# Re-planned step schedule for a DLRM tower kernel: gather transposes spread through the one-hot phase, Gram steps split by half, and the MLP split into three stages

A Trainium2 kernel in raw Bass, reviewed for correctness before it was run.

## The reference

~~~python
import numpy as np
import jax
import jax.numpy as jnp
def _softmax(x, axis=-1):
    return jax.nn.softmax(x, axis=axis)
def _gelu(x):
    return jax.nn.gelu(x, approximate=True)
def _silu(x):
    return jax.nn.silu(x)
def _sigmoid(x):
    return jax.nn.sigmoid(x)
def _layernorm(x, axis=-1, eps=1e-05):
    m = jnp.mean(x, axis=axis, keepdims=True)
    v = jnp.var(x, axis=axis, keepdims=True)
    return (x - m) / jnp.sqrt(v + eps)
def _scatter_add(tgt, idx, src, axis=0):
    return tgt.at[idx].add(src)
def _segment_sum(src, seg, n):
    return jax.ops.segment_sum(src, seg, n)
kernel_name = 'mk_dlrm_tower_d1_rec_r8_812003'
def setup_inputs(seed: int=0):
    np.random.seed(seed)
    _w = jnp.asarray
    def _rec_inputs():
        import jax
        import jax.numpy as jnp
        _tk = jax.random.key(seed)
        ids = jnp.stack([jax.random.randint(jax.random.fold_in(_tk, 200 + f), (512,), 0, v, jnp.int32) for f, v in enumerate([1000, 1000, 12500, 125000, 1000, 1250, 12500, 1000, 12500, 12500, 1250, 12500, 1000, 1250, 1250, 1000, 1000, 12500, 12500, 1250, 1250, 12500, 1250, 1000, 1000, 1250])], axis=1)
        tbl_0 = 0.05 * jax.random.normal(jax.random.fold_in(_tk, 500 + 0), (1000, 128), jnp.float32)
        tbl_1 = 0.05 * jax.random.normal(jax.random.fold_in(_tk, 500 + 1), (1000, 128), jnp.float32)
        tbl_2 = 0.05 * jax.random.normal(jax.random.fold_in(_tk, 500 + 2), (12500, 128), jnp.float32)
        tbl_3 = 0.05 * jax.random.normal(jax.random.fold_in(_tk, 500 + 3), (125000, 128), jnp.float32)
        tbl_4 = 0.05 * jax.random.normal(jax.random.fold_in(_tk, 500 + 4), (1000, 128), jnp.float32)
        tbl_5 = 0.05 * jax.random.normal(jax.random.fold_in(_tk, 500 + 5), (1250, 128), jnp.float32)
        tbl_6 = 0.05 * jax.random.normal(jax.random.fold_in(_tk, 500 + 6), (12500, 128), jnp.float32)
        tbl_7 = 0.05 * jax.random.normal(jax.random.fold_in(_tk, 500 + 7), (1000, 128), jnp.float32)
        tbl_8 = 0.05 * jax.random.normal(jax.random.fold_in(_tk, 500 + 8), (12500, 128), jnp.float32)
        tbl_9 = 0.05 * jax.random.normal(jax.random.fold_in(_tk, 500 + 9), (12500, 128), jnp.float32)
        tbl_10 = 0.05 * jax.random.normal(jax.random.fold_in(_tk, 500 + 10), (1250, 128), jnp.float32)
        tbl_11 = 0.05 * jax.random.normal(jax.random.fold_in(_tk, 500 + 11), (12500, 128), jnp.float32)
        tbl_12 = 0.05 * jax.random.normal(jax.random.fold_in(_tk, 500 + 12), (1000, 128), jnp.float32)
        tbl_13 = 0.05 * jax.random.normal(jax.random.fold_in(_tk, 500 + 13), (1250, 128), jnp.float32)
        tbl_14 = 0.05 * jax.random.normal(jax.random.fold_in(_tk, 500 + 14), (1250, 128), jnp.float32)
        tbl_15 = 0.05 * jax.random.normal(jax.random.fold_in(_tk, 500 + 15), (1000, 128), jnp.float32)
        tbl_16 = 0.05 * jax.random.normal(jax.random.fold_in(_tk, 500 + 16), (1000, 128), jnp.float32)
        tbl_17 = 0.05 * jax.random.normal(jax.random.fold_in(_tk, 500 + 17), (12500, 128), jnp.float32)
        tbl_18 = 0.05 * jax.random.normal(jax.random.fold_in(_tk, 500 + 18), (12500, 128), jnp.float32)
        tbl_19 = 0.05 * jax.random.normal(jax.random.fold_in(_tk, 500 + 19), (1250, 128), jnp.float32)
        tbl_20 = 0.05 * jax.random.normal(jax.random.fold_in(_tk, 500 + 20), (1250, 128), jnp.float32)
        tbl_21 = 0.05 * jax.random.normal(jax.random.fold_in(_tk, 500 + 21), (12500, 128), jnp.float32)
        tbl_22 = 0.05 * jax.random.normal(jax.random.fold_in(_tk, 500 + 22), (1250, 128), jnp.float32)
        tbl_23 = 0.05 * jax.random.normal(jax.random.fold_in(_tk, 500 + 23), (1000, 128), jnp.float32)
        tbl_24 = 0.05 * jax.random.normal(jax.random.fold_in(_tk, 500 + 24), (1000, 128), jnp.float32)
        tbl_25 = 0.05 * jax.random.normal(jax.random.fold_in(_tk, 500 + 25), (1250, 128), jnp.float32)
        _rk = jax.random.fold_in(_tk, 7)
        r_dense_features = 7.22013e-05 + 1.00017 * jax.random.normal(jax.random.fold_in(_rk, 101), (512, 128), jnp.float32)
        W_top1 = 0.0456912 * jax.random.normal(jax.random.fold_in(_tk, 801), (479, 512), jnp.float32)
        W_top2 = 0.0441942 * jax.random.normal(jax.random.fold_in(_tk, 802), (512, 256), jnp.float32)
        W_top3 = 0.0625 * jax.random.normal(jax.random.fold_in(_tk, 803), (256, 1), jnp.float32)
        b_top1 = jnp.zeros((512,), jnp.float32)
        b_top2 = jnp.zeros((256,), jnp.float32)
        return (r_dense_features, ids, tbl_0, tbl_1, tbl_2, tbl_3, tbl_4, tbl_5, tbl_6, tbl_7, tbl_8, tbl_9, tbl_10, tbl_11, tbl_12, tbl_13, tbl_14, tbl_15, tbl_16, tbl_17, tbl_18, tbl_19, tbl_20, tbl_21, tbl_22, tbl_23, tbl_24, tbl_25, W_top1, b_top1, W_top2, b_top2, W_top3)
    r_dense_features, ids, tbl_0, tbl_1, tbl_2, tbl_3, tbl_4, tbl_5, tbl_6, tbl_7, tbl_8, tbl_9, tbl_10, tbl_11, tbl_12, tbl_13, tbl_14, tbl_15, tbl_16, tbl_17, tbl_18, tbl_19, tbl_20, tbl_21, tbl_22, tbl_23, tbl_24, tbl_25, W_top1, b_top1, W_top2, b_top2, W_top3 = _rec_inputs()
    def _L0_rec_setup():
        import jax, jax.numpy as jnp
        import numpy as np
        FEATURE_NUM = 27
        key = jax.random.key(seed)
        k1, k2 = jax.random.split(key)
        B, N, D = (8192, FEATURE_NUM - 1, 128)
        dense_features = jax.random.normal(k1, (B, D), dtype=jnp.float32)
        sparse_features = jax.random.normal(k2, (B, N, D), dtype=jnp.float32)
        return {'dense_features': dense_features, 'sparse_features': sparse_features}
    _L0_rec_all = _L0_rec_setup()
    _L0_rec_in = {k: v for k, v in _L0_rec_all.items() if k in ()}
    del _L0_rec_all
    return {'r_dense_features': r_dense_features, 'ids': ids, 'tbl_0': tbl_0, 'tbl_1': tbl_1, 'tbl_2': tbl_2, 'tbl_3': tbl_3, 'tbl_4': tbl_4, 'tbl_5': tbl_5, 'tbl_6': tbl_6, 'tbl_7': tbl_7, 'tbl_8': tbl_8, 'tbl_9': tbl_9, 'tbl_10': tbl_10, 'tbl_11': tbl_11, 'tbl_12': tbl_12, 'tbl_13': tbl_13, 'tbl_14': tbl_14, 'tbl_15': tbl_15, 'tbl_16': tbl_16, 'tbl_17': tbl_17, 'tbl_18': tbl_18, 'tbl_19': tbl_19, 'tbl_20': tbl_20, 'tbl_21': tbl_21, 'tbl_22': tbl_22, 'tbl_23': tbl_23, 'tbl_24': tbl_24, 'tbl_25': tbl_25, 'W_top1': W_top1, 'b_top1': b_top1, 'W_top2': W_top2, 'b_top2': b_top2, 'W_top3': W_top3}
def reference(r_dense_features, ids, tbl_0, tbl_1, tbl_2, tbl_3, tbl_4, tbl_5, tbl_6, tbl_7, tbl_8, tbl_9, tbl_10, tbl_11, tbl_12, tbl_13, tbl_14, tbl_15, tbl_16, tbl_17, tbl_18, tbl_19, tbl_20, tbl_21, tbl_22, tbl_23, tbl_24, tbl_25, W_top1, b_top1, W_top2, b_top2, W_top3):
    import jax
    import jax.numpy as jnp
    def _L0_rec_ref(dense_features, sparse_features):
        import jax, jax.numpy as jnp
        import numpy as np
        FEATURE_NUM = 27
        combined = jnp.concatenate([dense_features[:, None, :], sparse_features], axis=1)
        interactions = jnp.einsum('bfd,bgd->bfg', combined, combined)
        iu, ju = jnp.triu_indices(FEATURE_NUM, k=1)
        return interactions[:, iu, ju]
    e = jnp.stack([tbl_0[ids[:, 0]], tbl_1[ids[:, 1]], tbl_2[ids[:, 2]], tbl_3[ids[:, 3]], tbl_4[ids[:, 4]], tbl_5[ids[:, 5]], tbl_6[ids[:, 6]], tbl_7[ids[:, 7]], tbl_8[ids[:, 8]], tbl_9[ids[:, 9]], tbl_10[ids[:, 10]], tbl_11[ids[:, 11]], tbl_12[ids[:, 12]], tbl_13[ids[:, 13]], tbl_14[ids[:, 14]], tbl_15[ids[:, 15]], tbl_16[ids[:, 16]], tbl_17[ids[:, 17]], tbl_18[ids[:, 18]], tbl_19[ids[:, 19]], tbl_20[ids[:, 20]], tbl_21[ids[:, 21]], tbl_22[ids[:, 22]], tbl_23[ids[:, 23]], tbl_24[ids[:, 24]], tbl_25[ids[:, 25]]], axis=1)
    z = _L0_rec_ref(r_dense_features, e)
    z = z.reshape(z.shape[0], -1)
    h = jnp.concatenate([z, r_dense_features], axis=1)
    h = jnp.maximum(h @ W_top1 + b_top1, 0.0)
    h = jnp.maximum(h @ W_top2 + b_top2, 0.0)
    y = h @ W_top3
    return y
_drawn_inputs = setup_inputs
def setup_inputs(seed=0):
    import zlib
    import numpy as np
    out = dict(_drawn_inputs(seed))
    spreads = {'b_top1': (0.0, 0.1), 'b_top2': (0.0, 0.1)}
    factors = {}
    for name, (base, spread) in spreads.items():
        noise = np.random.default_rng([zlib.crc32(name.encode()), seed]).standard_normal(out[name].shape)
        drawn = base * np.exp(spread * noise) if base else spread * noise
        out[name] = jnp.asarray(drawn.astype(out[name].dtype))
    for name, factor in factors.items():
        out[name] = (out[name] * factor).astype(out[name].dtype)
    return out
~~~

## The kernel before

This version passed the check below.

~~~python
import concourse.bass as bass
from concourse import mybir
from contextlib import ExitStack
P = 128
D = 128
TILES = 4
NF = 27
SLOTS = (NF - 1) // 2
NPAIR = NF * SLOTS
ZC = 3
ZP = NPAIR // ZC
H1, H2 = 512, 256
N1, N2 = H1 // P, H2 // P
QUADS = 4
QG = P // QUADS
HALVES = 2
GH = QG // HALVES
TR = 125
ROWS = [1000, 1000, 12500, 125000, 1000, 1250, 12500, 1000, 12500, 12500, 1250, 12500, 1000, 1250,
        1250, 1000, 1000, 12500, 12500, 1250, 1250, 12500, 1250, 1000, 1000, 1250]
N_ONEHOT = 9
ONEHOT = sorted(range(len(ROWS)), key=lambda f: ROWS[f])[:N_ONEHOT]
GATHERED = [f for f in range(len(ROWS)) if f not in ONEHOT]
ORDER = [0] + [1 + f for f in ONEHOT + GATHERED]
GRP = 4
GROUPS = [GATHERED[i:i + GRP] for i in range(0, len(GATHERED), GRP)]
KMAX = max(ROWS[f] for f in ONEHOT) // TR
KH = KMAX // 2
TB = 3
RING = 2
OHB = 4
C_ID = 0
C_ROW = C_ID + P
C_NEG = C_ROW + 18
C_FAR = C_NEG + 18
C_LAST = C_FAR + SLOTS
C_END = C_LAST + SLOTS
def row_at(k, row, base):
    at = base + (0 if k == 8 else 8) + row
    return slice(at, at + 1)
def partner(k, i):
    if i == k:
        return NF - 1
    return k if k < i <= k + SLOTS else k + SLOTS
def build(nc, dense, ids, ids_rows, tables, consts, w1z, w1d, b1, w2, b2, w3, z_dram, out):
    f32, f32r, i32 = mybir.dt.float32, mybir.dt.float32r, mybir.dt.int32
    ALU, ACT = mybir.AluOpType, mybir.ActivationFunctionType
    steps, early = [("dense",)], N_ONEHOT - len(GROUPS)
    for j in range(N_ONEHOT):
        steps.append(("onehot", j))
        if j >= early:
            steps.append(("group", 0, j - early))
    steps.append(("gram", 0))
    for t in range(1, TILES):
        steps += [("group", t, g) for g in range(len(GROUPS))] + [("gram", t), ("mlp", t - 1)]
    steps.append(("mlp", TILES - 1))
    moves = [s for s in steps if s[0] in ("dense", "onehot", "group")]
    by_dve = [n for n, s in enumerate(moves) if s[0] == "group" and s[2] % 2 == 0]
    with ExitStack() as ctx:
        def sb(name, shape, dt=f32):
            return ctx.enter_context(nc.sbuf_tensor(name, shape, dt))
        def sem(name):
            return ctx.enter_context(nc.semaphore(name))
        ids_sb = sb("ids_sb", [P, TILES, len(ROWS)], i32)
        const_sb = sb("const_sb", [P, C_END])
        dense_sb = sb("dense_sb", [P, TILES, D])
        dense_t = sb("dense_t", [D, TILES, P])
        emb = sb("emb", [P, TILES, len(GATHERED), D])
        cols = sb("cols", [D, TILES, P, NF])
        ids_row = sb("ids_row", [P, TB, TILES * P], i32)
        table = sb("table", [TR, TB, KMAX, D])
        table_hi = sb("table_hi", [TR, 2, KMAX, D], f32r)
        table_lo = sb("table_lo", [TR, 2, KMAX, D], f32r)
        onehot = sb("onehot", [TR, OHB, KH, TILES * P], f32r)
        distance = sb("distance", [TR, 2, TILES * P])
        z = sb("z", [P, 2, SLOTS, QG])
        zt = sb("zt", [P, 2, ZC, P])
        w1z_sb = sb("w1z_sb", [P, ZC, H1])
        w1d_sb = sb("w1d_sb", [D, H1])
        w2_sb = sb("w2_sb", [P, N1, H2])
        b2_sb = sb("b2_sb", [P, N2])
        w3_sb = sb("w3_sb", [P, N2])
        h1 = sb("h1", [P, N1, P])
        h2 = sb("h2", [P, N2, P])
        y_sb = sb("y_sb", [P, TILES])
        def bank(name):
            return ctx.enter_context(nc.psum_tensor(name, [P, 512], f32))
        ring = [bank(f"ring{i}") for i in range(RING)]
        gram = [bank(f"gram{i}") for i in range(HALVES)]
        h1_ps = [bank(f"h1_ps{i}") for i in range(2)]
        h2_ps = [bank(f"h2_ps{i}") for i in range(N2)]
        ident = const_sb[:, C_ID:C_ID + P]
        s_ids, s_const, s_dense, s_w1, s_w2 = map(sem, ("s_ids", "s_const", "s_dense", "s_w1", "s_w2"))
        s_gather = [[sem(f"s_gather{t}_{g}") for g in range(len(GROUPS))] for t in range(TILES)]
        s_table = [sem(f"s_table{i}") for i in range(TB)]
        s_idrow = [sem(f"s_idrow{i}") for i in range(TB)]
        s_hi, s_lo, s_oh = sem("s_hi"), sem("s_lo"), sem("s_oh")
        s_dist, s_oha = sem("s_dist"), sem("s_oha")
        s_ohused = sem("s_ohused")
        s_full = sem("s_full")
        s_act, s_dve = sem("s_act"), sem("s_dve")
        s_clear = sem("s_clear")
        s_ones = sem("s_ones")
        s_gram = sem("s_gram")
        s_near, s_far, s_z = sem("s_near"), sem("s_far"), sem("s_z")
        s_store = [sem(f"s_store{i}") for i in range(2)]
        s_zt = [sem(f"s_zt{i}") for i in range(2)]
        s_h1m, s_h1 = sem("s_h1m"), sem("s_h1")
        s_h1d = sem("s_h1d")
        s_h2m, s_h2, s_h2d = sem("s_h2m"), sem("s_h2"), sem("s_h2d")
        s_ym, s_y, s_out = sem("s_ym"), sem("s_y"), sem("s_out")
        def empties(n):
            if n in by_dve:
                return s_dve, by_dve.index(n) + 1
            return s_act, n + 1 - len([m for m in by_dve if m < n])
        def filled(n):
            if moves[n][0] == "onehot":
                return s_ohused, 2 * (moves[n][1] + 1)
            return s_full, len([m for m in moves[:n + 1] if m[0] != "onehot"])
        def ktiles(j):
            return ROWS[ONEHOT[j]] // TR
        def column_out(n):
            s = moves[n]
            if s[0] == "group":
                at = 1 + N_ONEHOT + GRP * s[2]
                return cols[:, s[1], :, at:at + len(GROUPS[s[2]])].rearrange("d p f -> d f p")
            return cols[:, :, :, 0 if s[0] == "dense" else 1 + s[1]]
        def column_in(n):
            s = moves[n]
            if s[0] == "group":
                k = len(GROUPS[s[2]])
                return ring[n % RING][:, 0:k * P].rearrange("d (f p) -> d f p", p=P)
            return ring[n % RING][:, :].rearrange("d (t p) -> d t p", p=P)
        def z_rows(t):
            return z_dram[t].rearrange("(k i) (q g) -> q i k g", i=NF, q=QUADS)
        block = ctx.enter_context(nc.Block())
        @block.sync
        def _(sp):
            def load_table(j):
                k = ktiles(j)
                if j >= TB:
                    sp.wait_ge(s_lo, j - TB + 1)
                    sp.wait_ge(s_oh, 2 * (j - TB + 1))
                    sp.wait_ge(s_oha, 2 * (j - TB + 1))
                sp.dma_start(ids_row[:, j % TB, :],
                             ids_rows[ONEHOT[j]:ONEHOT[j] + 1, :].to_broadcast([P, TILES * P])
                             ).then_inc(s_idrow[j % TB], 16)
                rows = tables[ONEHOT[j]].rearrange("(p k) d -> p k d", k=k)
                for a, b in ((0, TR // 16 * 16), (TR // 16 * 16, TR)):
                    sp.dma_start(table[a:b, j % TB, 0:k, :], rows[a:b]).then_inc(s_table[j % TB], 16)
            for j in range(N_ONEHOT // 2):
                load_table(j)
            sp.dma_start(w1z_sb[0:ZP, :, :], w1z).then_inc(s_w1, 16)
            sp.dma_start(w1z_sb[ZP:ZP + 1, 0, :], b1).then_inc(s_w1, 16)
            sp.dma_start(w1d_sb[:], w1d).then_inc(s_w1, 16)
            sp.dma_start(w2_sb[:], w2.rearrange("(k p) n -> p k n", p=P)).then_inc(s_w2, 16)
            sp.dma_start(b2_sb[:], b2).then_inc(s_w2, 16)
            sp.dma_start(w3_sb[:], w3).then_inc(s_w2, 16)
            for j in range(N_ONEHOT // 2, N_ONEHOT):
                load_table(j)
            sp.wait_ge(s_ones, 1)
            for t in range(TILES):
                sp.wait_ge(s_z, HALVES * (t + 1))
                for q in (range(QUADS) if t < TILES - 1 else range(QUADS // 2)):
                    sp.dma_start(z_rows(t)[q], z[32 * q:32 * q + NF, t % 2]).then_inc(s_store[t % 2], 16)
                sp.wait_ge(s_store[t % 2], 16 * QUADS * (t // 2 + 1))
                if t >= 2:
                    sp.wait_ge(s_h1m, 2 * (t - 1))
                sp.dma_start(zt[0:ZP, t % 2], z_dram[t].rearrange("(c p) b -> p c b", p=ZP)
                             ).then_inc(s_zt[t % 2], 16)
            sp.wait_ge(s_y, TILES)
            sp.dma_start(out.rearrange("(p t) o -> p (t o)", t=TILES), y_sb[:]).then_inc(s_out, 16)
            sp.wait_ge(s_out, 16)
        @block.gpsimd
        def _(pool):
            pool.wait_ge(s_ids, 16)
            for t in range(TILES):
                for n, f in enumerate(GATHERED):
                    nc.gpsimd.indirect_dma_start(
                        emb[:, t, n, :], None, tables[f],
                        bass.IndirectOffsetOnAxis(ap=ids_sb[:, t, f:f + 1], axis=0),
                    ).then_inc(s_gather[t][n // GRP], 16)
        @block.tensor
        def _(pe):
            n = 0
            def claim():
                if n >= RING:
                    pe.wait_ge(*empties(n - RING))
            pe.wait_ge(s_const, 16)
            for s in steps:
                if s[0] == "dense":
                    pe.wait_ge(s_dense, 16)
                    for t in range(TILES):
                        last = nc.tensor.transpose(ring[0][:, t * P:(t + 1) * P], dense_sb[:, t, :], ident)
                    last.then_inc(s_full, 1)
                    n += 1
                elif s[0] == "onehot":
                    j, k = s[1], ktiles(s[1])
                    claim()
                    pe.wait_ge(s_hi, j + 1)
                    pe.wait_ge(s_lo, j + 1)
                    for half in range(2):
                        pe.wait_ge(s_oh, 2 * j + half + 1)
                        for c in range(k // 2):
                            if c == k // 2 - 1:
                                pe.wait_ge(s_oha, 2 * j + half + 1)
                            row = half * (k // 2) + c
                            for part in (table_hi, table_lo):
                                last = nc.tensor.matmul(
                                    ring[n % RING][:, :], part[:, j % 2, row, :],
                                    onehot[:, (2 * j + half) % OHB, c, :],
                                    start=(row == 0 and part is table_hi),
                                    stop=(row == k - 1 and part is table_lo))
                        if half == 0:
                            last.then_inc(s_ohused, 1)
                    last.then_inc(s_ohused, 1)
                    n += 1
                elif s[0] == "group":
                    _, t, g = s
                    claim()
                    pe.wait_ge(s_gather[t][g], 16 * len(GROUPS[g]))
                    for i in range(len(GROUPS[g])):
                        last = nc.tensor.transpose(ring[n % RING][:, i * P:(i + 1) * P],
                                                   emb[:, t, GRP * g + i, :], ident)
                    last.then_inc(s_full, 1)
                    n += 1
                elif s[0] == "gram":
                    t = s[1]
                    at = max(m for m in range(len(moves)) if moves[m][:2] == ("group", t))
                    for engine in (True, False):
                        pe.wait_ge(*empties(max(m for m in range(at + 1) if (m in by_dve) == engine)))
                    if t == 0:
                        pe.wait_ge(s_clear, 1)
                    for half in range(HALVES):
                        if t:
                            pe.wait_ge(s_z, HALVES * (t - 1) + half + 1)
                        for g in range(GH):
                            for q in range(QUADS):
                                x = cols[:, t, QG * q + GH * half + g, :]
                                last = nc.tensor.matmul(
                                    gram[half][32 * q:32 * q + NF, NF * g:NF * (g + 1)], x, x,
                                    start=True, stop=True, tile_position=(0, 32 * q))
                        last.then_inc(s_gram, 1)
                else:
                    t = s[1]
                    if t == 0:
                        pe.wait_ge(s_w1, 48)
                        pe.wait_ge(s_w2, 48)
                    if t:
                        pe.wait_ge(s_h1, t)
                        pe.wait_ge(s_h1d, t)
                    for m in range(N1):
                        o = h1_ps[m // 2][:, (m % 2) * P:(m % 2 + 1) * P]
                        nc.tensor.matmul(o, w1d_sb[:, m * P:(m + 1) * P], dense_t[:, t, :],
                                         start=(m % 2 == 0), stop=False, skip_group_check=True)
                    pe.wait_ge(s_zt[t % 2], 16 * (t // 2 + 1))
                    for m in range(N1):
                        o = h1_ps[m // 2][:, (m % 2) * P:(m % 2 + 1) * P]
                        for c in range(ZC):
                            k = ZP + 1 if c == 0 else ZP
                            last = nc.tensor.matmul(o, w1z_sb[0:k, c, m * P:(m + 1) * P],
                                                    zt[0:k, t % 2, c, :], start=False,
                                                    stop=(c == ZC - 1), skip_group_check=True)
                        if m % 2:
                            last.then_inc(s_h1m, 1)
                    for m in range(N2):
                        if m == 0 and t:
                            pe.wait_ge(s_h2, t)
                            pe.wait_ge(s_h2d, t)
                            pe.wait_ge(s_y, t)
                        for c in range(N1):
                            if m == 0 and c == 0:
                                pe.wait_ge(s_h1, t + 1)
                            if m == 0 and c == 2:
                                pe.wait_ge(s_h1d, t + 1)
                            last = nc.tensor.matmul(h2_ps[m][:, 0:P], w2_sb[:, c, m * P:(m + 1) * P],
                                                    h1[:, c, :], start=(c == 0), stop=(c == N1 - 1))
                        last.then_inc(s_h2m, 1)
                    for m in range(N2):
                        pe.wait_ge(*((s_h2, t + 1) if m == 0 else (s_h2d, t + 1)))
                        last = nc.tensor.matmul(h2_ps[0][:, P:P + 1], h2[:, m, :], w3_sb[:, m:m + 1],
                                                start=(m == 0), stop=(m == N2 - 1))
                    last.then_inc(s_ym, 1)
        @block.scalar
        def _(act):
            act.dma_start(ids_sb[:], ids).then_inc(s_ids, 16)
            act.dma_start(const_sb[:], consts).then_inc(s_const, 16)
            act.dma_start(dense_sb[:], dense.rearrange("(p t) d -> p t d", t=TILES)).then_inc(s_dense, 16)
            def share(j):
                k = ktiles(j)
                act.wait_ge(s_idrow[j % TB], 16 * (j // TB + 1))
                if j:
                    act.wait_ge(s_oha, 2 * j)
                for half in range(2):
                    row = (half + 1) * (k // 2) - 1
                    nc.scalar.activation(distance[:, half, :], ids_row[0:TR, j % TB, :], ACT.Abs,
                                         bias=const_sb[0:TR, row_at(k, row, C_NEG)]).then_inc(s_dist, 1)
                for half in range(2):
                    h = 2 * j + half
                    if h >= OHB:
                        act.wait_ge(s_ohused, h - OHB + 1)
                    act.wait_ge(s_dist, h + 1)
                    nc.scalar.activation(onehot[:, h % OHB, k // 2 - 1, :], distance[:, half, :], ACT.Relu,
                                         bias=1.0, scale=-1.0).then_inc(s_oha, 1)
            def part_hi(j):
                act.wait_ge(s_table[j % TB], 32 * (j // TB + 1))
                if j >= 2:
                    act.wait_ge(s_ohused, 2 * (j - 1))
                nc.scalar.activation(table_hi[:, j % 2, 0:ktiles(j), :], table[:, j % TB, 0:ktiles(j), :],
                                     ACT.Copy).then_inc(s_hi, 1)
            part_hi(0)
            act.wait_ge(s_const, 16)
            share(0)
            n = 0
            for s in steps:
                if s in moves:
                    if s[0] == "dense":
                        act.wait_ge(s_full, n + 1)
                        nc.scalar.activation(dense_t[:], column_in(n), ACT.Copy)
                    if s[0] == "onehot" and s[1] + 1 < N_ONEHOT:
                        part_hi(s[1] + 1)
                        share(s[1] + 1)
                    if n not in by_dve:
                        act.wait_ge(*filled(n))
                        nc.scalar.activation(column_out(n), column_in(n), ACT.Copy).then_inc(s_act, 1)
                    n += 1
                elif s == ("gram", TILES - 1):
                    act.wait_ge(s_z, HALVES * TILES)
                    for q in range(QUADS // 2, QUADS):
                        act.dma_start(z_rows(s[1])[q], z[32 * q:32 * q + NF, s[1] % 2]).then_inc(s_store[s[1] % 2], 16)
                elif s[0] == "mlp":
                    t = s[1]
                    act.wait_ge(s_h1m, 2 * t + 1)
                    if t:
                        act.wait_ge(s_h2m, N2 * t)
                    nc.scalar.activation(h1[:, 0:2, :], h1_ps[0][:, 0:2 * P].rearrange("p (m b) -> p m b", b=P),
                                         ACT.Relu).then_inc(s_h1, 1)
                    act.wait_ge(s_h2m, N2 * t + 1)
                    if t:
                        act.wait_ge(s_ym, t)
                    nc.scalar.activation(h2[:, 0, :], h2_ps[0][:, 0:P], ACT.Relu,
                                         bias=b2_sb[:, 0:1]).then_inc(s_h2, 1)
        @block.vector
        def _(dve):
            for half in range(HALVES):
                last = nc.vector.memset(gram[half][:, :], 0.0)
            last.then_inc(s_clear, 1)
            nc.vector.memset(zt[96:P, :, :, :], 1.0).then_inc(s_ones, 1)
            dve.wait_ge(s_const, 16)
            def prepare(j):
                k = ktiles(j)
                dve.wait_ge(s_table[j % TB], 32 * (j // TB + 1))
                dve.wait_ge(s_hi, j + 1)
                if j >= 2:
                    dve.wait_ge(s_ohused, 2 * (j - 1))
                nc.vector.tensor_tensor(table_lo[:, j % 2, 0:k, :], table[:, j % TB, 0:k, :],
                                        table_hi[:, j % 2, 0:k, :].bitcast(f32),
                                        ALU.subtract).then_inc(s_lo, 1)
                dve.wait_ge(s_idrow[j % TB], 16 * (j // TB + 1))
                for half in range(2):
                    h = 2 * j + half
                    if h >= OHB:
                        dve.wait_ge(s_ohused, h - OHB + 1)
                    for c in range(k // 2 - 1):
                        row = half * (k // 2) + c
                        last = nc.vector.tensor_scalar(
                            onehot[:, h % OHB, c, :], ids_row[0:TR, j % TB, :],
                            const_sb[0:TR, row_at(k, row, C_ROW)], None, ALU.is_equal)
                    last.then_inc(s_oh, 1)
            prepare(0)
            n = 0
            for s in steps:
                if s[0] == "onehot" and s[1] + 1 < N_ONEHOT:
                    prepare(s[1] + 1)
                if s in moves:
                    if n in by_dve:
                        dve.wait_ge(*filled(n))
                        nc.vector.tensor_copy(column_out(n), column_in(n)).then_inc(s_dve, 1)
                    n += 1
                elif s[0] == "gram":
                    t = s[1]
                    if t >= 2:
                        dve.wait_ge(s_store[t % 2], 16 * QUADS * (t // 2))
                    for half in range(HALVES):
                        dve.wait_ge(s_gram, HALVES * t + half + 1)
                        g = gram[half][:, 0:GH * NF].rearrange("p (g j) -> p j g", j=NF)
                        o = z[:, t % 2, :, GH * half:GH * (half + 1)]
                        nc.vector.tensor_copy(o, g[:, 0:SLOTS, :]).then_inc(s_near, 1)
                        dve.wait_ge(s_near, HALVES * t + half + 1)
                        nc.vector.copy_predicated(
                            o, const_sb[:, C_FAR:C_FAR + SLOTS].bitcast(i32).unsqueeze(2).to_broadcast([P, SLOTS, GH]),
                            g[:, SLOTS:2 * SLOTS, :]).then_inc(s_far, 1)
                        dve.wait_ge(s_far, HALVES * t + half + 1)
                        nc.vector.copy_predicated(
                            o, const_sb[:, C_LAST:C_LAST + SLOTS].bitcast(i32).unsqueeze(2).to_broadcast([P, SLOTS, GH]),
                            g[:, NF - 1:NF, :].to_broadcast([P, SLOTS, GH])).then_inc(s_z, 1)
                elif s[0] == "mlp":
                    t = s[1]
                    dve.wait_ge(s_h1m, 2 * t + 2)
                    if t:
                        dve.wait_ge(s_h2m, N2 * t)
                    nc.vector.tensor_scalar(h1[:, 2:4, :], h1_ps[1][:, 0:2 * P].rearrange("p (m b) -> p m b", b=P),
                                            0.0, None, ALU.max).then_inc(s_h1d, 1)
                    dve.wait_ge(s_h2m, N2 * t + 2)
                    if t:
                        dve.wait_ge(s_ym, t)
                    nc.vector.tensor_scalar(h2[:, 1, :], h2_ps[1][:, 0:P], b2_sb[:, 1:2], 0.0,
                                            ALU.add, ALU.max).then_inc(s_h2d, 1)
                    dve.wait_ge(s_ym, t + 1)
                    nc.vector.tensor_copy(y_sb[:, t:t + 1], h2_ps[0][:, P:P + 1]).then_inc(s_y, 1)
def kernel(**inputs):
    import numpy as np
    import concourse.bacc as bacc
    from concourse.bass_utils import run_bass_kernel_spmd
    nc = bacc.Bacc("TRN2", target_bir_lowering=False, num_devices=1)
    arrays = {}
    def given(name, a):
        arrays[name] = a = np.ascontiguousarray(a)
        return nc.dram_tensor(name, a.shape, mybir.dt.from_np(a.dtype), kind="ExternalInput").ap()
    ids = np.asarray(inputs["ids"]).reshape(P, TILES, len(ROWS))
    w1 = np.asarray(inputs["W_top1"])
    iu, ju = np.triu_indices(NF, k=1)
    row_of = {(int(a), int(b)): r for r, (a, b) in enumerate(zip(iu, ju))}
    pair_rows = []
    consts = np.zeros((P, C_END), np.float32)
    consts[:, C_ID:C_ID + P] = np.eye(P)
    rows = np.concatenate([np.arange(P * k).reshape(P, k) for k in (8, 10)], axis=1)
    consts[:, C_ROW:C_ROW + 18] = rows
    consts[:, C_NEG:C_NEG + 18] = -rows
    for k in range(SLOTS):
        for i in range(NF):
            j = partner(k, i)
            a, b = sorted((ORDER[i], ORDER[j]))
            pair_rows.append(row_of[a, b])
            at = {k: None, k + SLOTS: C_FAR, NF - 1: C_LAST}[j] if i != k else C_LAST
            if at is not None:
                consts[i::32, at + k] = 1.0
    args = [
        given("dense", inputs["r_dense_features"]),
        given("ids", ids),
        given("ids_rows", ids.transpose(2, 1, 0).reshape(len(ROWS), TILES * P)),
        [given(f"tbl_{f}", inputs[f"tbl_{f}"]) for f in range(len(ROWS))],
        given("consts", consts),
        given("w1z", w1[pair_rows].reshape(ZC, ZP, H1).transpose(1, 0, 2)),
        given("w1d", w1[NPAIR:]),
        given("b1", np.asarray(inputs["b_top1"]).reshape(1, H1)),
        given("w2", inputs["W_top2"]),
        given("b2", np.asarray(inputs["b_top2"]).reshape(N2, P).T),
        given("w3", np.asarray(inputs["W_top3"]).reshape(N2, P).T),
        nc.dram_tensor("z_dram", (TILES, NPAIR, P), mybir.dt.float32, kind="Internal").ap(),
        nc.dram_tensor("y", (TILES * P, 1), mybir.dt.float32, kind="ExternalOutput").ap(),
    ]
    build(nc, *args)
    r = run_bass_kernel_spmd(nc, [arrays], core_ids=[0])
    return r.results[0]["y"]
~~~

## The change

The change replaces the fixed step list with one that places each group of gathered-row transposes in the one-hot phase where its gathers should have arrived, using a rate of gathers per one-hot table. The Gram step becomes one step per PSUM half and the MLP becomes `mlp1`, `mlp2` and `mlp3`, so that transposes, Gram halves and layers of different tiles fill each other's waits. TensorE, ScalarE and VectorE still walk the same `steps` list, and the semaphore thresholds stay tied to tile, half and move number.

~~~diff
--- before.py
+++ after.py
@@ -27,8 +27,9 @@
 KMAX = max(ROWS[f] for f in ONEHOT) // TR
 KH = KMAX // 2
 TB = 3
 RING = 2
+GATHERS_PER_TABLE, GATHERS_AHEAD = 3.3, 4
 OHB = 4
 C_ID = 0
 C_ROW = C_ID + P
 C_NEG = C_ROW + 18
@@ -44,17 +45,40 @@
     return k if k < i <= k + SLOTS else k + SLOTS
 def build(nc, dense, ids, ids_rows, tables, consts, w1z, w1d, b1, w2, b2, w3, z_dram, out):
     f32, f32r, i32 = mybir.dt.float32, mybir.dt.float32r, mybir.dt.int32
     ALU, ACT = mybir.AluOpType, mybir.ActivationFunctionType
-    steps, early = [("dense",)], N_ONEHOT - len(GROUPS)
+    groups = [("group", t, g) for t in range(TILES) for g in range(len(GROUPS))]
+    steps = [("dense",)]
     for j in range(N_ONEHOT):
         steps.append(("onehot", j))
-        if j >= early:
-            steps.append(("group", 0, j - early))
-    steps.append(("gram", 0))
-    for t in range(1, TILES):
-        steps += [("group", t, g) for g in range(len(GROUPS))] + [("gram", t), ("mlp", t - 1)]
-    steps.append(("mlp", TILES - 1))
+        while (groups[0][1] * len(GATHERED) + (groups[0][2] + 1) * GRP
+               <= GATHERS_AHEAD + GATHERS_PER_TABLE * (j + 1)):
+            steps.append(groups.pop(0))
+    def take(t, n):
+        while n and groups and groups[0][1] <= t:
+            steps.append(groups.pop(0))
+            n -= 1
+    take(0, GRP)
+    steps.append(("gram", 0, 0))
+    take(1, 1)
+    steps.append(("gram", 0, 1))
+    take(1, NF)
+    steps.append(("gram", 1, 0))
+    take(2, 1)
+    steps.append(("gram", 1, 1))
+    take(2, 1)
+    steps.append(("mlp1", 0))
+    take(2, 1)
+    steps.append(("mlp2", 0))
+    take(2, 1)
+    steps += [("mlp1", 1), ("mlp3", 0)]
+    take(2, NF)
+    steps += [("mlp2", 1), ("gram", 2, 0), ("mlp3", 1)]
+    take(3, 1)
+    steps.append(("gram", 2, 1))
+    take(3, NF)
+    steps += [("gram", 3, 0), ("gram", 3, 1), ("mlp1", 2), ("mlp2", 2), ("mlp3", 2)]
+    steps += [("mlp1", 3), ("mlp2", 3), ("mlp3", 3)]
     moves = [s for s in steps if s[0] in ("dense", "onehot", "group")]
     by_dve = [n for n, s in enumerate(moves) if s[0] == "group" and s[2] % 2 == 0]
     with ExitStack() as ctx:
         def sb(name, shape, dt=f32):
@@ -224,25 +248,26 @@
                                                    emb[:, t, GRP * g + i, :], ident)
                     last.then_inc(s_full, 1)
                     n += 1
                 elif s[0] == "gram":
-                    t = s[1]
-                    at = max(m for m in range(len(moves)) if moves[m][:2] == ("group", t))
-                    for engine in (True, False):
-                        pe.wait_ge(*empties(max(m for m in range(at + 1) if (m in by_dve) == engine)))
+                    _, t, half = s
+                    if half == 0:
+                        at = max(moves.index(("onehot", N_ONEHOT - 1)),
+                                 moves.index(("group", t, len(GROUPS) - 1)))
+                        for engine in (True, False):
+                            pe.wait_ge(*empties(max(m for m in range(at + 1) if (m in by_dve) == engine)))
                     if t == 0:
                         pe.wait_ge(s_clear, 1)
-                    for half in range(HALVES):
-                        if t:
-                            pe.wait_ge(s_z, HALVES * (t - 1) + half + 1)
-                        for g in range(GH):
-                            for q in range(QUADS):
-                                x = cols[:, t, QG * q + GH * half + g, :]
-                                last = nc.tensor.matmul(
-                                    gram[half][32 * q:32 * q + NF, NF * g:NF * (g + 1)], x, x,
-                                    start=True, stop=True, tile_position=(0, 32 * q))
-                        last.then_inc(s_gram, 1)
-                else:
+                    else:
+                        pe.wait_ge(s_z, HALVES * (t - 1) + half + 1)
+                    for g in range(GH):
+                        for q in range(QUADS):
+                            x = cols[:, t, QG * q + GH * half + g, :]
+                            last = nc.tensor.matmul(
+                                gram[half][32 * q:32 * q + NF, NF * g:NF * (g + 1)], x, x,
+                                start=True, stop=True, tile_position=(0, 32 * q))
+                    last.then_inc(s_gram, 1)
+                elif s[0] == "mlp1":
                     t = s[1]
                     if t == 0:
                         pe.wait_ge(s_w1, 48)
                         pe.wait_ge(s_w2, 48)
@@ -262,8 +287,10 @@
                                                     zt[0:k, t % 2, c, :], start=False,
                                                     stop=(c == ZC - 1), skip_group_check=True)
                         if m % 2:
                             last.then_inc(s_h1m, 1)
+                elif s[0] == "mlp2":
+                    t = s[1]
                     for m in range(N2):
                         if m == 0 and t:
                             pe.wait_ge(s_h2, t)
                             pe.wait_ge(s_h2d, t)
@@ -275,8 +302,10 @@
                                 pe.wait_ge(s_h1d, t + 1)
                             last = nc.tensor.matmul(h2_ps[m][:, 0:P], w2_sb[:, c, m * P:(m + 1) * P],
                                                     h1[:, c, :], start=(c == 0), stop=(c == N1 - 1))
                         last.then_inc(s_h2m, 1)
+                else:
+                    t = s[1]
                     for m in range(N2):
                         pe.wait_ge(*((s_h2, t + 1) if m == 0 else (s_h2d, t + 1)))
                         last = nc.tensor.matmul(h2_ps[0][:, P:P + 1], h2[:, m, :], w3_sb[:, m:m + 1],
                                                 start=(m == 0), stop=(m == N2 - 1))
@@ -323,19 +352,21 @@
                     if n not in by_dve:
                         act.wait_ge(*filled(n))
                         nc.scalar.activation(column_out(n), column_in(n), ACT.Copy).then_inc(s_act, 1)
                     n += 1
-                elif s == ("gram", TILES - 1):
+                elif s == ("gram", TILES - 1, HALVES - 1):
                     act.wait_ge(s_z, HALVES * TILES)
                     for q in range(QUADS // 2, QUADS):
                         act.dma_start(z_rows(s[1])[q], z[32 * q:32 * q + NF, s[1] % 2]).then_inc(s_store[s[1] % 2], 16)
-                elif s[0] == "mlp":
+                elif s[0] == "mlp1":
                     t = s[1]
                     act.wait_ge(s_h1m, 2 * t + 1)
                     if t:
                         act.wait_ge(s_h2m, N2 * t)
                     nc.scalar.activation(h1[:, 0:2, :], h1_ps[0][:, 0:2 * P].rearrange("p (m b) -> p m b", b=P),
                                          ACT.Relu).then_inc(s_h1, 1)
+                elif s[0] == "mlp2":
+                    t = s[1]
                     act.wait_ge(s_h2m, N2 * t + 1)
                     if t:
                         act.wait_ge(s_ym, t)
                     nc.scalar.activation(h2[:, 0, :], h2_ps[0][:, 0:P], ACT.Relu,
@@ -377,36 +408,38 @@
                         dve.wait_ge(*filled(n))
                         nc.vector.tensor_copy(column_out(n), column_in(n)).then_inc(s_dve, 1)
                     n += 1
                 elif s[0] == "gram":
-                    t = s[1]
+                    _, t, half = s
                     if t >= 2:
                         dve.wait_ge(s_store[t % 2], 16 * QUADS * (t // 2))
-                    for half in range(HALVES):
-                        dve.wait_ge(s_gram, HALVES * t + half + 1)
-                        g = gram[half][:, 0:GH * NF].rearrange("p (g j) -> p j g", j=NF)
-                        o = z[:, t % 2, :, GH * half:GH * (half + 1)]
-                        nc.vector.tensor_copy(o, g[:, 0:SLOTS, :]).then_inc(s_near, 1)
-                        dve.wait_ge(s_near, HALVES * t + half + 1)
-                        nc.vector.copy_predicated(
-                            o, const_sb[:, C_FAR:C_FAR + SLOTS].bitcast(i32).unsqueeze(2).to_broadcast([P, SLOTS, GH]),
-                            g[:, SLOTS:2 * SLOTS, :]).then_inc(s_far, 1)
-                        dve.wait_ge(s_far, HALVES * t + half + 1)
-                        nc.vector.copy_predicated(
-                            o, const_sb[:, C_LAST:C_LAST + SLOTS].bitcast(i32).unsqueeze(2).to_broadcast([P, SLOTS, GH]),
-                            g[:, NF - 1:NF, :].to_broadcast([P, SLOTS, GH])).then_inc(s_z, 1)
-                elif s[0] == "mlp":
+                    dve.wait_ge(s_gram, HALVES * t + half + 1)
+                    g = gram[half][:, 0:GH * NF].rearrange("p (g j) -> p j g", j=NF)
+                    o = z[:, t % 2, :, GH * half:GH * (half + 1)]
+                    far, last = (const_sb[:, c:c + SLOTS].bitcast(i32).unsqueeze(2).to_broadcast([P, SLOTS, GH])
+                                 for c in (C_FAR, C_LAST))
+                    nc.vector.tensor_copy(o, g[:, 0:SLOTS, :]).then_inc(s_near, 1)
+                    dve.wait_ge(s_near, HALVES * t + half + 1)
+                    nc.vector.copy_predicated(o, far, g[:, SLOTS:2 * SLOTS, :]).then_inc(s_far, 1)
+                    dve.wait_ge(s_far, HALVES * t + half + 1)
+                    nc.vector.copy_predicated(o, last, g[:, NF - 1:NF, :].to_broadcast([P, SLOTS, GH])
+                                              ).then_inc(s_z, 1)
+                elif s[0] == "mlp1":
                     t = s[1]
                     dve.wait_ge(s_h1m, 2 * t + 2)
                     if t:
                         dve.wait_ge(s_h2m, N2 * t)
                     nc.vector.tensor_scalar(h1[:, 2:4, :], h1_ps[1][:, 0:2 * P].rearrange("p (m b) -> p m b", b=P),
                                             0.0, None, ALU.max).then_inc(s_h1d, 1)
+                elif s[0] == "mlp2":
+                    t = s[1]
                     dve.wait_ge(s_h2m, N2 * t + 2)
                     if t:
                         dve.wait_ge(s_ym, t)
                     nc.vector.tensor_scalar(h2[:, 1, :], h2_ps[1][:, 0:P], b2_sb[:, 1:2], 0.0,
                                             ALU.add, ALU.max).then_inc(s_h2d, 1)
+                elif s[0] == "mlp3":
+                    t = s[1]
                     dve.wait_ge(s_ym, t + 1)
                     nc.vector.tensor_copy(y_sb[:, t:t + 1], h2_ps[0][:, P:P + 1]).then_inc(s_y, 1)
 def kernel(**inputs):
     import numpy as np
~~~

## The check

The check is the build for the chip, then a run in the instruction-level simulator with its race detector on. The run must end, and the outputs must be finite and agree with the reference within bounds. The ways it can end:

A. it passes
B. a data race: two accesses to the same memory (SBUF, PSUM or DRAM) that nothing orders, a PSUM bank conflict among them
C. a semaphore race: a wait that different increments can meet, or an increment or clear that is not ordered with a wait and can change what the wait sees
D. deadlock or hang: instructions wait on each other for ever, whether the build finds the cycle, the simulator stops, or the run times out
E. NaN or inf turns up in an output or on the way
F. wrong values: finite, but they differ from the reference by more than the check allows
G. a read of memory that was never written or still holds another tile's data, or an access out of bounds
H. the build refuses the kernel: no space, an operand or instruction that the hardware rules do not allow, or a check of the builder such as low-precision accumulation
I. the chip stops the program with an error

## The review, before the run

**Expanded schedule.** All nine one-hot tables have 1000 rows, and 17 gathered features give five groups per tile. The bounds `4 + 3.3*(j+1)` run 7.3, 10.6, …, 33.7, with no ties. Exactly one group therefore follows each one-hot step, (0,0) to (0,4) and then (1,0) to (1,3). `take(0, GRP)` adds nothing. The rest is: gram00, g14, gram01, gram10, g20, gram11, g21, mlp1(0), g22, mlp2(0), g23, mlp1(1), mlp3(0), g24, mlp2(1), gram20, mlp3(1), g30, gram21, g31–g34, gram30, gram31, then tiles 2 and 3 in series. All 30 moves appear once.

**`cols` before Gram (least trusted).** Tile 0's last group is now move 10, while the last one-hot is move 17, so the old rule would have read unfinished columns. The new `at` takes the later of the two.
- Tile 0: `at` = 17, waiting for VectorE's move 16 and ScalarE's move 17.
- Tile 1: moves 19 and 18.
- Tile 2: moves 24 and 23.
- Tile 3: moves 29 and 28.

Each engine copies in order, so every column of the tile is covered. Half 1 follows half 0 on the same engine with no later writer.

**Counts.** `empties(18)` gives 19 − 5 = 14, and ScalarE has 14 moves up to 18. `s_full` and `s_ohused` are computed from `moves`, so they follow the new order.

**Ring banks.** `claim()` waits on move n−2, whichever engine drains it. Adjacent VectorE moves (19/20, 24/25) use different banks.

**Gram banks.** TensorE waits `s_z >= HALVES*(t-1)+half+1` before rewriting a half. The (t, half) order stays 00, 01, 10, 11, 20, 21, 30, 31, so the thresholds for `s_gram`, `s_near`, `s_far` and `s_z` hold. Both tile 0 halves wait for `s_clear`.

**`z` and `zt`.** VectorE waits for 64 on `s_store[t % 2]` before tiles 2 and 3 overwrite `z`. The SP queue reloads `zt` after `s_h1m` reaches 2 and 4. ScalarE's half of the last store sits at `("gram", 3, 1)` behind `s_z >= 8`, ahead of mlp1(2), so SP can reach 128.

**MLP overlap.** mlp1(1) now runs before mlp3(0).
- `h1_ps` is protected by `s_h1 >= 1` and `s_h1d >= 1`.
- The `h1` overwrite waits for `s_h2m >= 2`, and mlp2(0) precedes it on TensorE.
- The `h2` overwrite waits for `s_ym >= t`. mlp3(t−1) precedes mlp2(t) for every t.
- Bank `h2_ps[0]`: mlp3 waits for ScalarE's read through `s_h2`. mlp2(t) waits for VectorE's y copy through `s_y >= t`. The Trainium skill's PSUM page warns that two engines in one bank and quadrant collide even on disjoint columns; these waits keep them apart.
- No accumulation group is left open across a step boundary.

**Deadlock.** One-hot phase: `prepare(j+1)` and `part_hi(j+1)` wait on TensorE only for one-hot j−1 to be finished, and the group between uses a ring slot released by an earlier step. Gathers depend only on `ids`. Tail: gram10 needs move 19, which VectorE copies right after gram00. mlp1(1) needs tile 1's `z`, complete at gram11. mlp2(1) needs `s_y >= 1`, from VectorE's mlp3(0), which comes earlier. gram20 needs the tile 0 stores, issued after `s_z >= 2`. No wait points to a later step of another engine.

**Branches.** ScalarE has no mlp3 work and falls through. The reused name `last` on VectorE is harmless, since `prepare` has its own local. Mask APs, shapes and arithmetic are unchanged. `dense_t` still precedes the `s_act` increment of the next ScalarE copy.

Chances: A 93%, B 2%, C 1%, D 2%, E 0.3%, F 0.7%, G 0.5%, H 0.4%, I 0.1%.

Forecast: A

## The result

The version passed the check.

## An earlier try

An earlier version of this change read memory that it had not written, or went out of bounds:

~~~text
RuntimeError: Attempt to read data for sbuf tensor cols (id: 11) accessed memory that's partially uninitialized
~~~

From that version to this one:

~~~diff
--- before.py
+++ after.py
@@ -251,7 +251,8 @@
                 elif s[0] == "gram":
                     _, t, half = s
                     if half == 0:
-                        at = moves.index(("group", t, len(GROUPS) - 1))
+                        at = max(moves.index(("onehot", N_ONEHOT - 1)),
+                                 moves.index(("group", t, len(GROUPS) - 1)))
                         for engine in (True, False):
                             pe.wait_ge(*empties(max(m for m in range(at + 1) if (m in by_dve) == engine)))
                     if t == 0:
~~~

## Which parts matter

Each of these was run through the same check:

- the change without its part at lines 338 to 397 (from `act.wait_ge(s_h2m, N2 * t + 1)`) of the kernel before: read memory that it had not written, or went out of bounds ("RuntimeError: Attempt to read data for sbuf tensor z (id: 18) accessed memory that's partially uninitialized")

## Why

**Columns of `cols` before the first Gram.** `cols[:, 0]` is read by the two `gram` steps of tile 0, half of its rows in each, and two engines fill it from the ring banks. In the kernel before, the last group of tile 0 followed the last one-hot, so waiting up to that group covered every earlier move.

The new list breaks this. Group (0, 4) is move 10 and the last one-hot is move 17. The earlier try still used `at = moves.index(("group", t, len(GROUPS) - 1))`, so at tile 0 it waited for VectorE's move 10 and ScalarE's move 9.

On TensorE, `claim()` for move 17 had waited for move 15 to be copied, and for move 18 it had waited for move 16. By count, the one copy into `cols` that tile 0 needed and nothing covered was ScalarE's move 17, which writes feature position 9 for all four tiles. The earlier try stopped with "Attempt to read data for sbuf tensor cols (id: 11) accessed memory that's partially uninitialized". The message names the tensor and not the column, but that column is the only gap the count finds.

The present line takes the `max` with `moves.index(("onehot", N_ONEHOT - 1))`. The two waits become `s_dve >= 5` (moves 2, 6, 10, 12, 16) and `s_act >= 13` (move 17). For tiles 1 to 3 the last group lies at moves 19, 24 and 29, after move 17, so the `max` changes nothing there.

**Step granularity on VectorE.** `steps` now holds eight `gram` steps instead of four, and TensorE and VectorE must each do one half per step. The run with the part at lines 338 to 397 left out puts back, among other things, VectorE's loop over both halves. VectorE then handles tile 0 twice, and `s_z` rises to 4 from tile 0 alone.

SP's wait for tile 1, `sp.wait_ge(s_z, HALVES * (t + 1))`, asks for exactly 4. It can therefore pass before `z[:, 1]` is written. That run stopped on a read of `z`, which fits this path, though the message names no instruction. In the present version each step adds one to `s_near`, `s_far` and `s_z`, in the order (0,0), (0,1), (1,0) and so on, so every threshold means the half it names.

**Gram banks.** TensorE rewrites a half of tile t only after `pe.wait_ge(s_z, HALVES * (t - 1) + half + 1)`, which counts VectorE's last read of that half for tile t−1. Tile 0 waits for `s_clear` in both halves.

**MLP stages.** Layers of two tiles now interleave: `mlp1` of tile 1 runs before `mlp3` of tile 0.
- `h1_ps` is reused only after `s_h1` and `s_h1d` reach t.
- `h1` is overwritten only after `s_h2m` reaches `N2 * t`, which follows `mlp2` of the previous tile.
- `h2` is overwritten only after `s_ym` reaches t.
- `h2_ps[0]`, which also holds the y column, is rewritten only after `s_h2` and `s_y` reach t.

For every t, `mlp3` of tile t−1 precedes `mlp2` of tile t in the list. The opposite order would leave TensorE waiting in `mlp2` for an `s_y` increment that needs its own later matmul (not run).

**What is not settled.** No run removes an MLP wait or the `s_clear` wait, so their need rests on reading. The run with the part left out reverts ScalarE's `mlp2` branch and VectorE's `mlp1` label as well, and it stopped at its first error, so it says nothing certain about those. No timing is shown, so whether the gather rate is well chosen is open.

## On a chip

No run on a chip is shown. The Trainium skill's PSUM page says that two engines in one bank and quadrant at once raise an error even on disjoint columns; by the code's waits the y column and the layer-two output in `h2_ps[0]` are kept apart, but only the simulator has exercised them at its own timings.

## The review in hindsight

The forecast was right. The deciding step was to number the moves: "Tile 0's last group is now move 10, while the last one-hot is move 17, so the old rule would have read unfinished columns." The earlier try failed in just that way, on `cols`. The review then gave the two moves each tile waits for and noted that each engine copies in order, which closes the place.

It could have been narrower: `claim()` already covers moves 15 and 16, so under the old rule only the copy of move 17 was left open.

On the VectorE side, the review checked that the thresholds hold because the (t, half) order is kept. It did not say what a consumer still working on both halves per step would do to `s_z`, and the run with that part left out stopped on a read of `z`, which fits a partial edit breaking there. That is a missing emphasis, not an error.

## What to carry to other kernels

When a schedule is reordered, look for waits that stand for "everything before this item", and number the items again: here a wait on the last group covered the one-hot copies only while that group came after them. When a step is split in two, check that every engine that walks the list does each part of its work once, because repeated work can raise a shared semaphore and let a later threshold pass early. Write the thresholds out per tile and half and check which increments can meet each one.
